# A change to a kernel

A Trainium2 kernel in raw Bass. Each change is traced through the code before it is run; then its result is given, and at the end why.

## The inputs

The reference program's inputs, by name, type and shape:

~~~text
L0_attn_x: float32 [4, 1024, 128]
L0_attn_norm_w: float32 [128]
L0_attn_conv_w: float32 [128, 1, 3]
L0_attn_conv_b: float32 [128]
L0_attn_a: float32 [128]
L0_attn_b: float32 [128]
L0_attn_mlp_norm_w: float32 [128]
L0_attn_w_gate: float32 [128, 512]
L0_attn_b_gate: float32 [512]
L0_attn_w_up: float32 [128, 512]
L0_attn_b_up: float32 [512]
L0_attn_w_down: float32 [512, 128]
L0_attn_b_down: float32 [128]
L0_ffn_gate_w: float32 [64, 128]
L0_ffn_gate_bias: float32 [64]
L0_ffn_Wg: float32 [64, 88, 128]
L0_ffn_Wu: float32 [64, 88, 128]
L0_ffn_Wd: float32 [64, 128, 88]
L0_ffn_Sg: float32 [176, 128]
L0_ffn_Su: float32 [176, 128]
L0_ffn_Sd: float32 [128, 176]
~~~

## The kernel

This version passes the check below. Parts that the changes do not touch are left out, as marked.

~~~python
from contextlib import ExitStack
import concourse.bass as bass
from concourse import mybir
F32 = mybir.dt.float32
BF16 = mybir.dt.bfloat16
I32 = mybir.dt.int32
U32 = mybir.dt.uint32
ALU = mybir.AluOpType
ACT = mybir.ActivationFunctionType
AX_X = mybir.AxisListType.X
P = 128
NB = 4
T = 1024
NT = NB * T // P
C = 512
CT = C // P
NC = NB * T // C
SC = T // C
HID = 512
NM = HID // P
E = 64
I = 88
K = 8
NG = 8
EG = E // NG
TOPG = 4
SJ = 2
ROUTED_SCALE = 2.5
RMS_EPS = 1e-6
LN_EPS = 1e-5
BIG = 1e30
GONE = -3e38
BATCHES = (3, 3, 2)
NBAT = len(BATCHES)
FIRST = [sum(BATCHES[:b]) for b in range(NBAT + 1)]
LAST = [f - 1 for f in FIRST[1:]]
ET = [n * CT * K + E for n in BATCHES]
ET0 = [sum(ET[:b]) for b in range(NBAT + 1)]
QUAD = 4
NQ = ET0[-1] // QUAD
Q0 = [e // QUAD for e in ET0]
UN = 4
SUM_AT = (15, 18, 21, 24, 26)
WT = 2
WT0 = NT - WT * (SUM_AT[0] - 1)
FILL_PARTS = 4
V_NORM, V_CW, V_CB, V_A, V_B, V_MN, V_BG, V_BU = 0, 1, 4, 5, 6, 7, 8, 8 + NM
NV = 8 + 2 * NM
M_LG, M_SS, M_YB = 0, 256, 264
H_RANK, H_CNT, H_END, H_START = 0, 256, 257, 320
GROUPS = ((0, 2), (2, 4), (4, NC))
def group_of(c):
    return max(g for g, (lo, hi) in enumerate(GROUPS) if lo <= c)
def batch_of(c):
    return max(b for b in range(NBAT) if FIRST[b] <= c)
def build(nc, x, vecs, w_gate, w_up, w_down, b_down, gate_wT, gate_bias, wgu, wd, sgu, sd, out, xs, os):
    with ExitStack() as ctx:
        def sb(name, shape, dt=F32):
            return ctx.enter_context(nc.sbuf_tensor(name, shape, dt))
        def psum(name, shape, dt=F32):
            return ctx.enter_context(nc.psum_tensor(name, shape, dt))
        def sem(name):
            return ctx.enter_context(nc.semaphore(name))
# ... lines 64 to 152 left out
        GU = psum("GU", [P, 4, 512])
        XT = psum("XT", [P, 512])
        HT = psum("HT", [P, 512])
        OT = psum("OT", [P, 512])
        MI = psum("MI", [P, 512])
# ... lines 158 to 162 left out
        s_zero = sem("s_zero")
        d_fill = [sem(f"d_fill{b}") for b in range(NBAT)]
        s_const = sem("s_const")
        s_cdve = sem("s_cdve")
# ... lines 167 to 171 left out
        s_root2 = sem("s_root2")
        s_root3 = sem("s_root3")
        s_inv3 = sem("s_inv3")
        s_ycol = sem("s_ycol")
# ... lines 176 to 180 left out
        p_yb = sem("p_yb")
# ... lines 182 to 184 left out
        p_ss2 = sem("p_ss2")
# ... lines 186 to 197 left out
        p_lg = sem("p_lg")
        s_sc = sem("s_sc")
        s_sel = sem("s_sel")
        p_rank = sem("p_rank")
# ... lines 202 to 213 left out
        s_wk = sem("s_wk")
        d_scat = [sem(f"d_scat{b}") for b in range(NBAT)]
        d_ld = [sem(f"d_ld{r}") for r in range(4)]
        d_st = [sem(f"d_st{r}") for r in range(4)]
# ... lines 218 to 236 left out
        def tiles(c):
            return range(c * CT, (c + 1) * CT)
        def span(c):
            return slice(c * CT, (c + 1) * CT)
        def ring(c):
            return slice(c % 4 * CT, (c % 4 + 1) * CT)
        def flat(ap):
            return ap.rearrange("p a b -> p (a b)")
        block = ctx.enter_context(nc.Block())
        @block.sync
        def _(sp):
            def load_x(c):
                sp.dma_start(x_all[:, span(c), :], x_t[:, span(c), :]).then_inc(d_x[c], 16)
            def fill(b, parts):
                n = ET[b] * P // parts
                for i in range(parts):
                    sp.dma_start(xs[b][i * n:(i + 1) * n, :].rearrange("(p n c) d -> p n (c d)", p=P, c=K),
                                 flat(ol[:, 0:2, :]).unsqueeze(1).to_broadcast([P, n // P // K, K * P])
                                 ).then_inc(d_fill[b], 16)
# ... lines 256 to 271 left out
            sp.dma_start(wd_sb[:, :], wd).then_inc(s_expw, 16)
            for b in range(1, NBAT):
                fill(b, FILL_PARTS)
            def load(b, q, u):
                sp.dma_start(xl[:, u % 4, :].rearrange("p (t d) -> p t d", d=P),
                             xs_t[b][:, bass.ds(q * QUAD, QUAD), :]).then_inc(d_ld[u % 4], 16)
            def store(b, q, u):
                sp.wait_ge(s_eo, q + (Q0[b] + 1))
                sp.dma_start(os_t[b][:, bass.ds(q * QUAD, QUAD), :],
                             ol[:, u % 4, :].rearrange("p (t d) -> p t d", d=P)).then_inc(d_st[u % 4], 16)
            def load_next(q):
                if q + 4 < NQ:
                    b = max(i for i in range(NBAT) if Q0[i] <= q + 4)
                    if q + 4 == Q0[b]:
                        sp.wait_ge(d_scat[b], 16 * BATCHES[b] * CT * K)
                    sp.wait_ge(p_tx, q + 1)
                    load(b, q + 4 - Q0[b], q)
            def store_last(q):
                if q >= 3:
                    b = max(i for i in range(NBAT) if Q0[i] <= q - 3)
                    store(b, q - 3 - Q0[b], q + 1)
            sp.wait_ge(s_res, NC)
            sp.wait_ge(d_scat[0], 16 * BATCHES[0] * CT * K)
            for q in range(4):
                load(0, q, q)
            for b in range(NBAT):
                for q in range(Q0[b], Q0[b] + 4):
                    load_next(q)
# ... lines 300 to 315 left out
        def _(pool):
# ... lines 317 to 334 left out
            for c in range(NC):
                pool.wait_ge(d_x[c], 16)
                g.tensor_tensor(x1r[:, span(c), :], x_all[:, span(c), :],
                                bdown_sb[:, :].unsqueeze(1).to_broadcast([P, CT, P]), ALU.add).then_inc(s_xb, 1)
            for b in range(NBAT):
                pool.wait_ge(s_x1r, FIRST[b + 1])
                pool.wait_ge(s_slot, b + 1)
                pool.wait_ge(d_fill[b], 16 * FILL_PARTS)
                for t in range(FIRST[b] * CT, FIRST[b + 1] * CT):
                    for k in range(K):
                        c = t * K + k
                        g.indirect_dma_start(
                            out=xs[b], out_offset=bass.IndirectOffsetOnAxis(ap=slots[:, c:c + 1], axis=0),
                            in_=x1r[:, t, :], in_offset=None).then_inc(d_scat[b], 16)
            for c in range(NC):
                b = batch_of(c)
                if c == FIRST[b]:
                    for r in range(4):
                        pool.wait_ge(d_st[r], 4 * Q0[b + 1])
                if c >= 2:
                    pool.wait_ge(s_acc, CT * K * (c - 1))
                for i, t in enumerate(tiles(c)):
                    for k in range(K):
                        g.indirect_dma_start(
                            out=gbuf[:, c % 2, i, k, :], out_offset=None, in_=os[b],
                            in_offset=bass.IndirectOffsetOnAxis(ap=slots[:, t * K + k:t * K + k + 1], axis=0)
                        ).then_inc(d_gat[c], 16)
        @block.tensor
        def _(pe):
            mm = nc.tensor.matmul
            tr = nc.tensor.transpose
            def transpose_x(k):
                pe.wait_ge(d_x[k], 16)
                if k >= 3:
                    pe.wait_ge(s_res, k - 2)
                elif k:
                    pe.wait_ge(s_xT, k)
                for i, t in enumerate(tiles(k)):
                    ins = tr(XT[:, i * P:(i + 1) * P], x_all[:, t, :], ident[:, :])
                ins.then_inc(p_xT, 1)
            def spread(c):
                pe.wait_ge(s_diag, c + 1)
                if c >= 2:
                    pe.wait_ge(s_sh, SJ * (c - 2) + 1)
                elif c:
                    pe.wait_ge(s_h, NM * c - 1)
                mm(GU[:, 0, :], ones[:, :], diag, start=True, stop=True).then_inc(p_rs, 1)
            def transpose_y(k):
                pe.wait_ge(s_yr, k + 1)
                if k >= 2:
                    pe.wait_ge(s_v, k - 1)
                elif k:
                    pe.wait_ge(s_yT, k)
                for i in range(CT):
                    ins = tr(OT[:, i * P:(i + 1) * P], yr[:, i * P:(i + 1) * P], ident[:, :])
                ins.then_inc(p_yT, 1)
            def neighbour(k):
                if k < NC and k % SC < SC - 1:
                    pe.wait_ge(s_ycol, k // SC + 1)
                    mm(MI[:, M_YB:M_YB + 1], x_all[:, (k + 1) * CT, :], ycol[:, :], start=True,
                       stop=True).then_inc(p_yb, 1)
            def square_sums(k):
                pe.wait_ge(s_sq2, k + 1)
                for i in range(CT):
                    ins = mm(MI[:, M_SS + i:M_SS + i + 1], x2q[:, i * P:(i + 1) * P], ones[:, 0:1], start=True,
                             stop=True)
                ins.then_inc(p_ss2, 1)
            def mlp_block(c, m):
                pe.wait_ge(s_z, c + 1)
                if m >= 2:
                    pe.wait_ge(s_h, NM * c + m - 1)
                elif m and c >= 2:
                    pe.wait_ge(s_sh, SJ * (c - 1))
                mm(GU[:, 2 * (m % 2), :], wgate_sb[:, m * P:(m + 1) * P], zT, start=True, stop=True)
                if m == 1 and c:
                    logits(c - 1)
                mm(GU[:, 2 * (m % 2) + 1, :], wup_sb[:, m * P:(m + 1) * P], zT, start=True, stop=True).then_inc(p_gu, 1)
            def mlp_base(c):
                if c + 1 < NC:
                    pe.wait_ge(s_yT, c + 2)
                else:
                    pe.wait_ge(s_v, c)
                for i in range(CT):
                    tok = slice(i * P, (i + 1) * P)
                    mm(OT[:, tok], x2T[:, c % 2, tok], ident[:, :], start=(i == 0), stop=False, skip_group_check=True)
            def mlp_down(c, m):
                pe.wait_ge(s_h, NM * c + m + 1)
                for i in range(CT):
                    tok = slice(i * P, (i + 1) * P)
                    ins = mm(OT[:, tok], h_sb[:, m, tok], wdown_sb[:, m, :], start=False, stop=(m == NM - 1),
                             skip_group_check=True)
                if m == NM - 1:
                    ins.then_inc(p_dn, 1)
            def transpose_x1(c, k):
                pe.wait_ge(s_x1r, c + 1)
                if k < NC:
                    pe.wait_ge(s_xT, k + 1)
                else:
                    pe.wait_ge(s_res, c)
                for i, t in enumerate(tiles(c)):
                    ins = tr(XT[:, i * P:(i + 1) * P], x1r[:, t, :], ident[:, :])
                ins.then_inc(p_x1, 1)
            def logits(c):
                pe.wait_ge(s_x1T, c + 1)
                for i in range(CT):
                    ins = mm(MI[:, M_LG + i * E:M_LG + (i + 1) * E], x1T[:, i * P:(i + 1) * P], gatew_sb[:, :],
                             start=True, stop=True)
                ins.then_inc(p_lg, 1)
            def ranks(c):
                b = batch_of(c)
                pe.wait_ge(s_sel, c + 1)
                if c:
                    pe.wait_ge(s_key, c)
                if b and c == FIRST[b]:
                    pe.wait_ge(s_woff, b)
                for f in range(FIRST[b], c):
                    for t in range(f % 4 * CT, (f % 4 + 1) * CT):
                        mm(HT[:, 0:CT * E], ones_bf[:, :], sel[:, t, :].unsqueeze(1).to_broadcast([P, CT, E]),
                           start=(f == FIRST[b] and t % CT == 0), stop=False, skip_group_check=True)
                for i in range(CT - 1):
                    n = CT - 1 - i
                    mm(HT[:, (i + 1) * E:CT * E], ones_bf[:, :],
                       sel[:, c % 4 * CT + i, :].unsqueeze(1).to_broadcast([P, n, E]),
                       start=(c == FIRST[b] and i == 0), stop=False, skip_group_check=True)
                ins = mm(HT[:, 0:CT * E], before_bf[:, :], flat(sel[:, ring(c), :]), start=False, stop=True,
                         skip_group_check=True)
                if c in LAST:
                    n = BATCHES[b] * CT
                    for i in range(n):
                        t = (FIRST[b] * CT + i) % (4 * CT)
                        ins = mm(HT[0:E, H_CNT:H_CNT + 1], sel[:, t, :], ones_bf[:, 0:1], start=(i == 0),
                                 stop=(i == n - 1), skip_group_check=True)
                ins.then_inc(p_rank, 1)
            def starts(b):
                pe.wait_ge(s_nt, b + 1)
                mm(HT[:, H_START:H_START + E], ntile_bf[:, :].to_broadcast([E, P]), before_bf[0:E, 0:E], start=True,
                   stop=True)
                mm(HT[0:E, H_END:H_END + 1], before_bf[0:E, 0:E], ntile_bf[:, :], start=True, stop=False)
                mm(HT[0:E, H_END:H_END + 1], ident_bf[:, :], ntile_bf[:, :], start=False,
                   stop=True).then_inc(p_start, 1)
            def tile_experts(b):
                pe.wait_ge(s_ended, b + 1)
                mm(HT[0:1, 0:ET[b]], ones_bf[0:E, 0:1], ended[:, 0:ET[b]], start=True,
                   stop=True).then_inc(p_erow, 1)
            def shared_block(c, j, k):
                if k - 1 < NC:
                    pe.wait_ge(s_h, NM * (k - 1) + 3 + j)
                else:
                    pe.wait_ge(s_sh, SJ * (c - 1) + j + 1)
                mm(GU[0:I, 2 * j, :], sgu_sb[:, 0, j, :], x1T, start=True, stop=True)
                mm(GU[0:I, 2 * j + 1, :], sgu_sb[:, 1, j, :], x1T, start=True, stop=True).then_inc(p_sh, 1)
            def shared_down(c):
                pe.wait_ge(s_sh, SJ * (c + 1))
                for i in range(CT):
                    tok = slice(i * P, (i + 1) * P)
                    for j in range(SJ):
                        ins = mm(XT[:, tok], hs[0:I, j, tok], sd_sb[:, j, :], start=(j == 0), stop=(j == SJ - 1))
                ins.then_inc(p_sd, 1)
            def step(k):
                front, mlp, route = k < NC, 0 <= k - 1 < NC, k >= 2
                c = k - 2
                if k == 0:
                    transpose_y(1)
                if k == 1:
                    pe.wait_ge(s_mlpw, 48)
                if k == 2:
                    pe.wait_ge(s_shw, 64)
                if c - 1 in LAST:
                    starts(batch_of(c - 1))
                if mlp:
                    mlp_block(k - 1, 0)
                if route:
                    transpose_x1(c, k)
                if mlp:
                    mlp_block(k - 1, 1)
                elif route:
                    logits(c)
                if c - 1 in LAST:
                    tile_experts(batch_of(c - 1))
                if mlp:
                    mlp_block(k - 1, 2)
                if front:
                    square_sums(k)
                neighbour(k + 1)
                if mlp:
                    mlp_block(k - 1, 3)
                    mlp_base(k - 1)
                if route:
                    shared_block(c, 0, k)
                    shared_block(c, 1, k)
                if mlp:
                    for m in range(NM):
                        mlp_down(k - 1, m)
                if front:
                    spread(k)
                if k and k + 1 < NC:
                    transpose_y(k + 1)
                if route:
                    shared_down(c)
                if k + 1 < NC:
                    transpose_x(k + 1)
                if route:
                    ranks(c)
            pe.wait_ge(s_const, 2)
            transpose_x(0)
            neighbour(0)
            transpose_y(0)
            for k in range(NC + 2):
                step(k)
            starts(NBAT - 1)
            tile_experts(NBAT - 1)
            def weight_starts(q, which, size):
                return nc.values_load_multi_w_load_instructions(
                    woff[0:1, which, bass.ds(q * QUAD, QUAD)], engines=[mybir.EngineType.PE],
                    min_val=0, max_val=(E - 1) * size,
                    skip_runtime_bounds_check_because="expert numbers are clamped to E - 1")[1]
            def is_at_least(q, n):
                return not isinstance(q, int) or q >= n
            def tr_x(q, u):
                pe.wait_ge(d_ld[u % 4], (q // 4 + 1) * 16 if isinstance(q, int) else (q - u) * 4 + 16 * (u // 4 + 1))
                if is_at_least(q, 1):
                    pe.wait_ge(s_xg, q)
                for i in range(QUAD):
                    ins = tr(XT[:, i * P:(i + 1) * P], xl[:, u % 4, i * P:(i + 1) * P], ident[:, :])
                ins.then_inc(p_tx, 1)
            def gate_up(q, u):
                at = weight_starts(q, 0, 2 * I)
                if isinstance(q, int) and q == NQ - 1:
                    pe.wait_ge(s_xg, NQ)
                for i in range(QUAD):
                    r = u % 2
                    ins = mm(GU[:, 2 * r + i // 2, (i % 2) * 2 * I:(i % 2 + 1) * 2 * I], xg[:, r, i * P:(i + 1) * P],
                             wgu_sb[:, bass.ds(at[i], 2 * I)], start=True, stop=True)
                ins.then_inc(p_eg, 1)
            def tr_h(q, u):
                pe.wait_ge(s_eh, q + 1)
                if is_at_least(q, 1):
                    pe.wait_ge(s_ht, q)
                for i in range(QUAD):
                    ins = tr(HT[0:I, i * P:(i + 1) * P], eh[:, u % 2, i * I:(i + 1) * I], ident[:, :])
                ins.then_inc(p_th, 1)
            def down(q, u):
                at = weight_starts(q, 1, P)
                if isinstance(q, int) and q == NQ - 1:
                    pe.wait_ge(s_ht, NQ)
                if is_at_least(q, 1):
                    pe.wait_ge(s_eo, q)
                for i in range(QUAD):
                    ins = mm(OT[:, i * P:(i + 1) * P], hT[0:I, u % 2, i * P:(i + 1) * P],
                             wd_sb[:, bass.ds(at[i], P)], start=True, stop=True)
                ins.then_inc(p_eo, 1)
            def quad(q, u):
                if not (isinstance(q, int) and q + 2 >= NQ):
                    tr_x(q + 2, u + 2)
                if not (isinstance(q, int) and q + 1 >= NQ):
                    gate_up(q + 1, u + 1)
                tr_h(q, u)
                if not (isinstance(q, int) and q == 0):
                    down(q - 1, u + 3)
            pe.wait_ge(s_res, NC)
            pe.wait_ge(s_woff, NBAT)
            pe.wait_ge(s_expw, 32)
            tr_x(0, 0)
            tr_x(1, 1)
            gate_up(0, 0)
            for q in range(UN):
                quad(q, q)
            with pe.Fori(1, NQ // UN - 1) as i:
# ... lines 603 to 608 left out
        def _(act):
# ... lines 610 to 614 left out
            def row_squares(c):
                act.wait_ge(d_x[c], 16)
                if c >= 3:
                    act.wait_ge(s_ss1, c - 2)
                for i, t in enumerate(tiles(c)):
                    ins = f(scratch[:, c % 3, i * P:(i + 1) * P], x_all[:, t, :], ACT.Square,
                            accum_out=ss1[:, t:t + 1])
                ins.then_inc(s_ss1, 1)
            def root_x(g):
                lo, hi = GROUPS[g]
                act.wait_ge(s_ss1, hi)
                f(root[:, 0, lo * CT:hi * CT], ss1[:, lo * CT:hi * CT], ACT.Sqrt, bias=eps[:, 0:1],
                  scale=1.0 / P).then_inc(s_root1, 1)
            def root_x2(c):
                act.wait_ge(p_ss2, c + 1)
                f(root[:, 1, span(c)], MI[:, M_SS:M_SS + CT], ACT.Sqrt, bias=eps[:, 0:1],
                  scale=1.0 / P).then_inc(s_root2, 1)
            def root_v(c):
                act.wait_ge(s_mv, c + 1)
                f(root[:, 2, span(c)], mv[:, span(c), 1], ACT.Sqrt, bias=eps[:, 1:2]).then_inc(s_root3, 1)
            def norm_x(k):
                act.wait_ge(s_inv1, group_of(k) + 1)
                if k:
                    act.wait_ge(p_yT, k)
                for i, t in enumerate(tiles(k)):
                    ins = f(yr[:, i * P:(i + 1) * P], x_all[:, t, :], ACT.Copy, scale=inv[:, 0, t:t + 1])
                ins.then_inc(s_yr, 1)
            def neighbour(k):
                if k < NC and k % SC < SC - 1:
                    if k:
                        act.wait_ge(p_yb, k // SC)
                    t = (k + 1) * CT
                    act.wait_ge(s_inv1, group_of(k + 1) + 1)
                    f(ycol[:, :], ident[:, 0:1], ACT.Copy, scale=inv[:, 0, t:t + 1]).then_inc(s_ycol, 1)
            def norm_v(c):
                act.wait_ge(s_inv3, c + 1)
                for i, t in enumerate(tiles(c)):
                    ins = f(x1r[:, t, :], vr[:, i * P:(i + 1) * P], ACT.Identity, bias=nmean[:, t:t + 1],
                            scale=inv[:, 2, t:t + 1])
                ins.then_inc(s_x1r, 1)
            def take_y(k):
                act.wait_ge(p_yT, k + 1)
                if k >= 2:
                    act.wait_ge(s_x2, k - 1)
                ins = f(yT[:, k % 2, 1:C + 1], OT[:, :], ACT.Identity, scale=vec[:, V_NORM:V_NORM + 1])
                if k % SC < SC - 1:
                    act.wait_ge(p_yb, k // SC + 1)
                    ins = f(yT[:, k % 2, C + 1:C + 2], MI[:, M_YB:M_YB + 1], ACT.Identity,
                            scale=vec[:, V_NORM:V_NORM + 1])
                ins.then_inc(s_yT, 1)
            def take_x(k):
                act.wait_ge(p_xT, k + 1)
                if k >= 2:
                    act.wait_ge(p_dn, k - 1)
                f(x2T[:, k % 2, :], XT[:, :], ACT.Identity, bias=vec[:, V_CB:V_CB + 1]).then_inc(s_xT, 1)
            def silu(c, m):
                n = NM * c + m
                act.wait_ge(p_gu, n + 1)
                if m >= 2:
                    act.wait_ge(s_h, n - 1)
                elif c >= 2:
                    act.wait_ge(s_sh, SJ * (c - 2) + m + 1)
                f(sil[:, m % 2, :], GU[:, 2 * (m % 2), :], ACT.Silu, bias=vec[:, V_BG + m:V_BG + m + 1]).then_inc(s_sil, 1)
            def take_x1(c):
                act.wait_ge(p_x1, c + 1)
                if c:
                    act.wait_ge(p_sh, SJ * c)
                f(x1T, XT[:, :], ACT.Copy).then_inc(s_x1T, 1)
            def squares(k):
                act.wait_ge(s_x2, k + 1)
                f(x2q, x2T[:, k % 2, :], ACT.Square).then_inc(s_sq2, 1)
            def scores(c):
                act.wait_ge(p_lg, c + 1)
                if c:
                    act.wait_ge(s_sel, c)
                f(flat(score), MI[:, M_LG:M_LG + CT * E], ACT.Sigmoid).then_inc(s_sc, 1)
            def shared_silu(c, j, k):
                n = SJ * c + j
                act.wait_ge(p_sh, n + 1)
                if k - 1 < NC:
                    act.wait_ge(s_h, NM * (k - 1) + 3 + j)
                else:
                    act.wait_ge(s_sh, SJ * (c - 1) + j + 1)
                f(sil[0:I, j, :], GU[0:I, 2 * j, :], ACT.Silu).then_inc(s_ssil, 1)
            row_squares(0)
            row_squares(1)
            root_x(0)
            norm_x(0)
            neighbour(0)
            take_y(0)
            take_x(0)
            norm_x(1)
            row_squares(2)
            take_y(1)
            row_squares(3)
            for k in range(NC + 2):
                front, mlp, route = k < NC, 0 <= k - 1 < NC, k >= 2
                if route:
                    root_v(k - 2)
                    norm_v(k - 2)
                if front and k:
                    take_x(k)
                if route:
                    nc.scalar.preload_act_table(ACT.Sigmoid)
                    take_x1(k - 2)
                    scores(k - 2)
                if k == 1:
                    for c in range(4, NC):
                        row_squares(c)
                if mlp:
                    silu(k - 1, 0)
                    silu(k - 1, 1)
                if front:
                    squares(k)
                neighbour(k + 1)
                if mlp:
                    silu(k - 1, 2)
                    silu(k - 1, 3)
                if route:
                    shared_silu(k - 2, 0, k)
                    shared_silu(k - 2, 1, k)
                nc.scalar.preload_act_table(ACT.Sqrt)
                if front:
                    root_x2(k)
                if k < 2:
                    root_x(k + 1)
                if k and k + 1 < NC:
                    norm_x(k + 1)
                    take_y(k + 1)
            def is_at_least(q, n):
                return not isinstance(q, int) or q >= n
            def take_x(q, u):
                act.wait_ge(p_tx, q + 1)
                if is_at_least(q, 2):
                    act.wait_ge(p_eg, q - 1)
                f(xg[:, u % 2, :], XT[:, :], ACT.Copy).then_inc(s_xg, 1)
            def expert_silu(q, u):
                r = u % 2
                act.wait_ge(p_eg, q + 1)
                if is_at_least(q, 2):
                    act.wait_ge(s_eh, q - 1)
                f(eg[:, r, :].rearrange("p (a t c) -> p a t c", a=2, t=2),
                  GU[:, 2 * r:2 * r + 2, 0:4 * I].rearrange("p a (t c) -> p a t c", c=2 * I)[:, :, :, 0:I],
                  ACT.Silu).then_inc(s_eg, 1)
            def take_out(q, u):
                act.wait_ge(p_eo, q + 1)
                if not isinstance(q, int):
                    act.wait_ge(d_st[u % 4], (q - u) * 4 + 16 * (u // 4))
                elif q >= 4:
                    act.wait_ge(d_st[u % 4], 16 * (q // 4))
                f(ol[:, u % 4, :], OT[:, :], ACT.Copy).then_inc(s_eo, 1)
            def quad(q, u):
                if not (isinstance(q, int) and q + 2 >= NQ):
                    take_x(q + 2, u + 2)
                if not (isinstance(q, int) and q + 1 >= NQ):
                    expert_silu(q + 1, u + 1)
                if not (isinstance(q, int) and q == 0):
                    take_out(q - 1, u - 1)
            act.wait_ge(s_res, NC)
            for b in range(NBAT):
                act.wait_ge(d_fill[b], 16 * FILL_PARTS)
            nc.scalar.preload_act_table(ACT.Silu)
            take_x(0, 0)
            take_x(1, 1)
            expert_silu(0, 0)
            for q in range(UN):
                quad(q, q)
            with act.Fori(1, NQ // UN - 1) as i:
                for u in range(UN):
                    quad(i * UN + u, u)
            for q in range(NQ - UN, NQ):
                quad(q, q)
            take_out(NQ - 1, NQ - 1)
# ... lines 788 to 791 left out
        def _(dve):
            v = nc.vector
            done = [0]
            def then(ins):
                done[0] += 1
                ins.then_inc(dv, 1)
                dve.wait_ge(dv, done[0])
            def bc(ap, *shape):
                return ap.to_broadcast(list(shape))
            def vc(c):
                return vec[:, c:c + 1]
# ... lines 803 to 809 left out
            def inverse_x(g):
                lo, hi = GROUPS[g]
                dve.wait_ge(s_root1, g + 1)
                v.reciprocal(inv[:, 0, lo * CT:hi * CT], root[:, 0, lo * CT:hi * CT]).then_inc(s_inv1, 1)
            def inverse_v(c):
                dve.wait_ge(s_root3, c + 1)
                then(v.reciprocal(inv[:, 2, span(c)], root[:, 2, span(c)]))
                v.scalar_tensor_tensor(out=nmean[:, span(c)], in0=mv[:, span(c), 0], scalar=-1.0,
                                       in1=inv[:, 2, span(c)], op0=ALU.mult, op1=ALU.mult).then_inc(s_inv3, 1)
            def diagonal(c):
                dve.wait_ge(s_root2, c + 1)
                then(v.reciprocal(inv[:, 1, span(c)], root[:, 1, span(c)]))
                v.tensor_tensor(diag.rearrange("p (t d) -> p t d", d=P), bc(ident[:, :].unsqueeze(1), P, CT, P),
                                bc(inv[:, 1, span(c)].unsqueeze(2), P, CT, P), ALU.mult).then_inc(s_diag, 1)
            def norm2(c):
                dve.wait_ge(p_rs, c + 1)
                v.scalar_tensor_tensor(out=zT, in0=x2T[:, c % 2, :], scalar=vc(V_MN), in1=GU[:, 0, :],
                                       op0=ALU.mult, op1=ALU.mult).then_inc(s_z, 1)
            def ssm(k):
                r = k % 2
                dve.wait_ge(s_yT, k + 1)
                if k % SC:
                    v.tensor_copy(yT[:, 1, 0:1], yT[:, 0, C:C + 1])
                    then(v.tensor_tensor_scan(scan[:, r, :], bc(tanh_a[:, 0:1], P, C), yT[:, r, 1:C + 1],
                                              scan[:, 1 - r, C - 1:C], ALU.mult, ALU.add))
                else:
                    v.tensor_tensor_scan(scan[:, r, :], bc(tanh_a[:, 0:1], P, C), yT[:, r, 1:C + 1], 0.0,
                                         ALU.mult, ALU.add)
            def conv(k):
                r = k % 2
                dve.wait_ge(s_xT, k + 1)
                for j in range(3):
                    then(v.scalar_tensor_tensor(out=x2T[:, r, :], in0=yT[:, r, j:j + C], scalar=vc(V_CW + j),
                                                in1=x2T[:, r, :], op0=ALU.mult, op1=ALU.add))
                v.scalar_tensor_tensor(out=x2T[:, r, :], in0=scan[:, r, :], scalar=vc(V_B), in1=x2T[:, r, :],
                                       op0=ALU.mult, op1=ALU.add).then_inc(s_x2, 1)
            def hidden(c, m):
                n = NM * c + m
                dve.wait_ge(s_sil, n + 1)
                v.scalar_tensor_tensor(out=h_sb[:, m, :], in0=GU[:, 2 * (m % 2) + 1, :], scalar=vc(V_BU + m),
                                       in1=sil[:, m % 2, :], op0=ALU.add, op1=ALU.mult).then_inc(s_h, 1)
            def mlp_out(c):
                dve.wait_ge(p_dn, c + 1)
                dve.wait_ge(s_xb, c + 1)
                v.tensor_tensor(vr, OT[:, :], flat(x1r[:, span(c), :]), ALU.add).then_inc(s_v, 1)
                dve.wait_ge(s_v, c + 1)
                for i in range(CT):
                    ins = v.bn_stats(stats[:, i, :], vr[:, i * P:(i + 1) * P])
                then(ins)
                for i, t in enumerate(tiles(c)):
                    ins = v.bn_aggr(mv[:, t, :], stats[:, i, :])
                ins.then_inc(s_mv, 1)
# ... lines 862 to 864 left out
            def group_sums(c):
                n = CT * NG
                dve.wait_ge(s_sc, c + 1)
                then(v.tensor_tensor(choice, score, bc(gbias_sb[:, :].unsqueeze(1), P, CT, E), ALU.add))
                then(v.tensor_reduce(m1, ch4, AX_X, ALU.max))
                then(v.tensor_tensor(ta4, ch4, bc(m1.unsqueeze(2), P, n, EG), ALU.is_equal))
                v.tensor_reduce(ties, ta4, AX_X, ALU.add)
                then(v.scalar_tensor_tensor(out=tb4, in0=ta4, scalar=-BIG, in1=ch4, op0=ALU.mult, op1=ALU.add))
            def group_seconds():
                v.tensor_reduce(m2, tb4, AX_X, ALU.max)
                then(v.tensor_scalar(ties, ties, 1.5, -BIG, ALU.is_lt, ALU.mult))
                then(v.tensor_tensor(ties, ties, m1, ALU.add))
                then(v.tensor_tensor(m2, m2, ties, ALU.max))
                then(v.tensor_tensor(gs, m1, m2, ALU.add))
            def compare_groups():
                g3 = gs.rearrange("p (t g) -> p t g", g=NG)
                mine = bc(g3.unsqueeze(3), P, CT, NG, NG)
                other = bc(g3.unsqueeze(2), P, CT, NG, NG)
                ta5, tb5 = (a.rearrange("p t (g e) -> p t g e", e=NG) for a in (tab_a, tab_b))
                then(v.tensor_tensor(ta5, other, mine, ALU.is_equal))
                v.tensor_tensor(tb5, other, mine, ALU.is_gt)
                then(v.tensor_tensor(ta5, ta5, bc(lower_g[:, :, :].unsqueeze(1), P, CT, NG, NG), ALU.mult))
            def mask_groups():
                n = CT * NG
                then(v.tensor_tensor(ta4, ta4, tb4, ALU.add))
                then(v.tensor_reduce(m1, ta4, AX_X, ALU.add))
                then(v.tensor_scalar(m2, m1, TOPG - 0.5, None, ALU.is_lt))
                then(v.tensor_tensor(ch4, ch4, bc(m2.unsqueeze(2), P, n, EG), ALU.mult))
                then(v.tensor_scalar(choice, choice, 0.0, None, ALU.add))
            def choose(c):
                for i in range(CT):
                    ins = v.max(top[:, i, :], choice[:, i, :])
                then(ins)
                for i in range(CT):
                    ins = v.match_replace(out=tab_a[:, i, :], in_to_replace=top[:, i, :], in_values=choice[:, i, :],
                                          imm_value=GONE)
                then(ins)
                if c >= 4:
                    dve.wait_ge(p_rank, c)
                then(v.tensor_scalar(sel[:, ring(c), :], tab_a, GONE, None, ALU.is_equal))
                v.tensor_tensor(tab_b, sel[:, ring(c), :], score, ALU.mult).then_inc(s_sel, 1)
            def weigh(c):
                dve.wait_ge(s_sel, c + 1)
                then(v.tensor_reduce(wsum[:, 0, :], tab_b, AX_X, ALU.add))
                then(v.tensor_scalar(wsum[:, 0, :], wsum[:, 0, :], 1e-20, None, ALU.add))
                then(v.reciprocal(wsum[:, 1, :], wsum[:, 0, :]))
                then(v.tensor_scalar(wsum[:, 1, :], wsum[:, 1, :], ROUTED_SCALE, None, ALU.mult))
                v.tensor_tensor(rw[:, span(c), :], tab_b, bc(wsum[:, 1, :].unsqueeze(2), P, CT, E), ALU.mult)
            def take_ranks(c):
                dve.wait_ge(p_rank, c + 1)
                v.scalar_tensor_tensor(out=flat(key[:, span(c), :]), in0=HT[:, 0:CT * E], scalar=1.0,
                                       in1=flat(sel[:, ring(c), :]), op0=ALU.add, op1=ALU.mult).then_inc(s_key, 1)
            def count_tiles(b):
                then(v.tensor_scalar(ntile_i[:, 0:1], HT[0:E, H_CNT:H_CNT + 1], float(P - 1), None, ALU.add))
                then(v.tensor_scalar(ntile_i[:, 1:2], ntile_i[:, 0:1], P.bit_length() - 1, None,
                                     ALU.logical_shift_right))
                v.tensor_copy(ntile_bf[:, :], ntile_i[:, 1:2]).then_inc(s_nt, 1)
            def assign_slots(b):
                dve.wait_ge(p_start, b + 1)
                v.tensor_copy(tile_end[:, :], HT[0:E, H_END:H_END + 1])
                then(v.tensor_scalar(start[:, :], HT[:, H_START:H_START + E], float(P), None, ALU.mult))
                for c in range(FIRST[b], FIRST[b + 1]):
                    then(v.tensor_tensor(tab_a, sel[:, ring(c), :], bc(start[:, :].unsqueeze(1), P, CT, E), ALU.mult))
                    then(v.tensor_tensor(key[:, span(c), :], key[:, span(c), :], tab_a, ALU.add))
                    for t in tiles(c):
                        ins = v.max(keys[:, t, :], key[:, t, :])
                then(ins)
                lo, hi = FIRST[b] * CT, FIRST[b + 1] * CT
                v.tensor_scalar(slots[:, lo * K:hi * K], flat(keys[:, lo:hi, :]), -1.0, None,
                                ALU.add).then_inc(s_slot, 1)
                v.tensor_scalar(ended[:, 0:ET[b]], iota_f[:, 0:ET[b]], tile_end[:, 0:1], None,
                                ALU.is_ge).then_inc(s_ended, 1)
            def weight_columns(b):
                dve.wait_ge(p_erow, b + 1)
                row = HT[0:1, 0:ET[b]]
                v.tensor_scalar(woff[0:1, 0, ET0[b]:ET0[b + 1]], row, float(E - 1), float(2 * I), ALU.min, ALU.mult)
                v.tensor_scalar(woff[0:1, 1, ET0[b]:ET0[b + 1]], row, float(E - 1), float(P), ALU.min,
                                ALU.mult).then_inc(s_woff, 1)
            def shared_hidden(c, j):
                dve.wait_ge(s_ssil, SJ * c + j + 1)
                if c:
                    dve.wait_ge(p_sd, c)
                v.tensor_tensor(hs[0:I, j, :], GU[0:I, 2 * j + 1, :], sil[0:I, j, :], ALU.mult).then_inc(s_sh, 1)
            def shared_out(c):
                dve.wait_ge(p_sd, c + 1)
                v.tensor_tensor(flat(x_all[:, span(c), :]), XT[:, :], flat(x1r[:, span(c), :]),
                                ALU.add).then_inc(s_res, 1)
            dve.wait_ge(s_cact, 1)
            inverse_x(0)
            for k in range(NC + 2):
                front, mlp, route = k < NC, 0 <= k - 1 < NC, k >= 2
                c = k - 2
                if route:
                    inverse_v(c)
                if c >= 1:
                    shared_out(c - 1)
                if front:
                    ssm(k)
                if c >= 1:
                    take_ranks(c - 1)
                if c - 1 in LAST:
                    count_tiles(batch_of(c - 1))
                    assign_slots(batch_of(c - 1))
                if front:
                    conv(k)
                if c - 1 in LAST:
                    weight_columns(batch_of(c - 1))
                if route:
                    group_sums(c)
                if mlp:
                    hidden(k - 1, 0)
                if route:
                    group_seconds()
                if mlp:
                    hidden(k - 1, 1)
                if route:
                    compare_groups()
                if mlp:
                    hidden(k - 1, 2)
                if route:
                    mask_groups()
                if mlp:
                    hidden(k - 1, 3)
                if route:
                    choose(c)
                    shared_hidden(c, 0)
                    shared_hidden(c, 1)
                if front:
                    diagonal(k)
                if k < 2:
                    inverse_x(k + 1)
                if route:
                    weigh(c)
                if mlp:
                    mlp_out(k - 1)
                if front:
                    norm2(k)
            shared_out(NC - 1)
            take_ranks(NC - 1)
            count_tiles(NBAT - 1)
            assign_slots(NBAT - 1)
            weight_columns(NBAT - 1)
            def is_at_least(q, n):
                return not isinstance(q, int) or q >= n
            def mul_h(q, u):
                r = u % 2
                dve.wait_ge(s_eg, q + 1)
                if is_at_least(q, 2):
                    dve.wait_ge(p_th, q - 1)
                v.tensor_tensor(
                    eh[:, r, :].rearrange("p (a t c) -> p a t c", a=2, t=2),
                    GU[:, 2 * r:2 * r + 2, 0:4 * I].rearrange("p a (t c) -> p a t c", c=2 * I)[:, :, :, I:2 * I],
                    eg[:, r, :].rearrange("p (a t c) -> p a t c", a=2, t=2), ALU.mult).then_inc(s_eh, 1)
            def take_h(q, u):
                dve.wait_ge(p_th, q + 1)
                if is_at_least(q, 2):
                    dve.wait_ge(p_eo, q - 1)
                v.tensor_copy(hT[0:I, u % 2, :], HT[0:I, :]).then_inc(s_ht, 1)
            def quad(q, u):
                if not (isinstance(q, int) and q + 1 >= NQ):
                    mul_h(q + 1, u + 1)
                take_h(q, u)
            wt3 = wtab[:, :].rearrange("p (k e) -> p k e", e=E)
            def slot_weights(t, n):
                one = bass.ds(t, 1)
                v.tensor_tensor(wt3, bc(key[:, one, :], P, K, E),
                                bc(keys[:, one, :].rearrange("p a k -> p k a"), P, K, E),
                                ALU.is_equal).then_inc(s_wk, 1)
                dve.wait_ge(s_wk, n + 1)
                v.tensor_tensor(wt3, wt3, bc(rw[:, one, :], P, K, E), ALU.mult).then_inc(s_wk, 1)
                dve.wait_ge(s_wk, n + 2)
                v.tensor_reduce(wk[:, bass.ds(t * K, K)], wt3, AX_X, ALU.add).then_inc(s_wk, 1)
                dve.wait_ge(s_wk, n + 3)
            def add_row(t, k):
                c, i = t // CT, t % CT
                v.scalar_tensor_tensor(
                    out=x_all[:, t, :], in0=gbuf[:, c % 2, i, k, :], scalar=wk[:, t * K + k:t * K + k + 1],
                    in1=x_all[:, t, :], op0=ALU.mult, op1=ALU.add).then_inc(s_acc, 1)
            def add_round(c, k):
                if k == 0:
                    dve.wait_ge(d_gat[c], 16 * CT * K)
                else:
                    dve.wait_ge(s_acc, CT * K * c + CT * k)
                for t in tiles(c):
                    add_row(t, k)
            def last_norm(c):
                dve.wait_ge(s_acc, CT * K * (c + 1))
                for i, t in enumerate(tiles(c)):
                    ins = v.bn_stats(cst[:, i, :], x_all[:, t, :])
                then(ins)
                for i, t in enumerate(tiles(c)):
                    ins = v.bn_aggr(cmv[:, t, :], cst[:, i, :])
                ins.then_inc(s_cmv, 1)
                dve.wait_ge(s_csd, c + 1)
                then(v.reciprocal(csd[:, 1, span(c)], csd[:, 0, span(c)]))
                for t in tiles(c):
                    ins = v.tensor_scalar(x_all[:, t, :], x_all[:, t, :], cmv[:, t, 0:1], csd[:, 1, t:t + 1],
                                          ALU.subtract, ALU.mult)
                ins.then_inc(s_out, 1)
# ... lines 1064 to 1074 left out
            for c, turn in enumerate(SUM_AT):
                for k in range(K):
                    quad(turn * UN + k, turn * UN + k)
                    add_round(c, k)
                if c + 1 < len(SUM_AT) and turn + 2 < SUM_AT[c + 1]:
                    with dve.Fori(turn + 2, SUM_AT[c + 1]) as i:
                        for u in range(UN):
# ... lines 1082 to 1088 left out
def kernel(**inputs):
# ... lines 1090 to 1113 left out
    aps = {n: nc.dram_tensor(n + "_dram", v.shape, mybir.dt.from_np(v.dtype), kind="ExternalInput").ap()
           for n, v in ins.items()}
    out = nc.dram_tensor("out_dram", (NB, T, P), F32, kind="ExternalOutput").ap()
    xs = [nc.dram_tensor(f"xs{b}_dram", (ET[b] * P, P), F32, kind="Internal").ap() for b in range(NBAT)]
    os = [nc.dram_tensor(f"os{b}_dram", (ET[b] * P, P), F32, kind="Internal").ap() for b in range(NBAT)]
# ... lines 1119 to 1122 left out
~~~

## The check

Each version is built for the chip and then run in the instruction-level simulator with its race detector on. The run must end, and the outputs must be finite and agree with the reference within bounds. A version can fail by a data race, a semaphore race, a deadlock, NaN or inf, wrong values, a read of memory that it has not written, or a refusal by the build. The simulator fills memory that was never written with NaN and refuses most reads of bytes that still belong to an earlier tile.

## Change 1, to the kernel above

~~~diff
--- before.py
+++ after.py
@@ -391,10 +391,14 @@
             def neighbour(k):
                 if k < NC and k % SC < SC - 1:
                     pe.wait_ge(s_ycol, k // SC + 1)
+                    if k >= 3:
+                        pe.wait_ge(s_sc, k - 2)
                     mm(MI[:, M_YB:M_YB + 1], x_all[:, (k + 1) * CT, :], ycol[:, :], start=True,
                        stop=True).then_inc(p_yb, 1)
             def square_sums(k):
                 pe.wait_ge(s_sq2, k + 1)
+                if k >= 2:
+                    pe.wait_ge(s_sc, k - 1)
                 for i in range(CT):
                     ins = mm(MI[:, M_SS + i:M_SS + i + 1], x2q[:, i * P:(i + 1) * P], ones[:, 0:1], start=True,
                              stop=True)
@@ -406,8 +410,6 @@
                 elif m and c >= 2:
                     pe.wait_ge(s_sh, SJ * (c - 1))
                 mm(GU[:, 2 * (m % 2), :], wgate_sb[:, m * P:(m + 1) * P], zT, start=True, stop=True)
-                if m == 1 and c:
-                    logits(c - 1)
                 mm(GU[:, 2 * (m % 2) + 1, :], wup_sb[:, m * P:(m + 1) * P], zT, start=True, stop=True).then_inc(p_gu, 1)
             def mlp_base(c):
                 if c + 1 < NC:
@@ -491,7 +493,7 @@
                         ins = mm(XT[:, tok], hs[0:I, j, tok], sd_sb[:, j, :], start=(j == 0), stop=(j == SJ - 1))
                 ins.then_inc(p_sd, 1)
             def step(k):
-                front, mlp, route = k < NC, 0 <= k - 1 < NC, k >= 2
+                front, mlp, route = k < NC, 0 <= k - 1 < NC, 2 <= k < NC + 2
                 c = k - 2
                 if k == 0:
                     transpose_y(1)
@@ -499,25 +501,25 @@
                     pe.wait_ge(s_mlpw, 48)
                 if k == 2:
                     pe.wait_ge(s_shw, 64)
+                if route:
+                    transpose_x1(c, k)
+                if mlp:
+                    mlp_block(k - 1, 0)
+                    mlp_block(k - 1, 1)
+                if route:
+                    logits(c)
+                if c >= 1:
+                    ranks(c - 1)
+                if mlp:
+                    mlp_block(k - 1, 2)
                 if c - 1 in LAST:
                     starts(batch_of(c - 1))
                 if mlp:
-                    mlp_block(k - 1, 0)
-                if route:
-                    transpose_x1(c, k)
-                if mlp:
-                    mlp_block(k - 1, 1)
-                elif route:
-                    logits(c)
-                if c - 1 in LAST:
-                    tile_experts(batch_of(c - 1))
-                if mlp:
-                    mlp_block(k - 1, 2)
+                    mlp_block(k - 1, 3)
+                neighbour(k + 1)
                 if front:
                     square_sums(k)
-                neighbour(k + 1)
                 if mlp:
-                    mlp_block(k - 1, 3)
                     mlp_base(k - 1)
                 if route:
                     shared_block(c, 0, k)
@@ -525,6 +527,8 @@
                 if mlp:
                     for m in range(NM):
                         mlp_down(k - 1, m)
+                if c - 1 in LAST:
+                    tile_experts(batch_of(c - 1))
                 if front:
                     spread(k)
                 if k and k + 1 < NC:
@@ -533,16 +537,12 @@
                     shared_down(c)
                 if k + 1 < NC:
                     transpose_x(k + 1)
-                if route:
-                    ranks(c)
             pe.wait_ge(s_const, 2)
             transpose_x(0)
             neighbour(0)
             transpose_y(0)
-            for k in range(NC + 2):
+            for k in range(NC + 3):
                 step(k)
-            starts(NBAT - 1)
-            tile_experts(NBAT - 1)
             def weight_starts(q, which, size):
                 return nc.values_load_multi_w_load_instructions(
                     woff[0:1, which, bass.ds(q * QUAD, QUAD)], engines=[mybir.EngineType.PE],
@@ -714,10 +714,10 @@
                     norm_v(k - 2)
                 if front and k:
                     take_x(k)
-                if route:
-                    nc.scalar.preload_act_table(ACT.Sigmoid)
+                if mlp:
+                    nc.scalar.preload_act_table(ACT.Silu)
+                if route:
                     take_x1(k - 2)
-                    scores(k - 2)
                 if k == 1:
                     for c in range(4, NC):
                         row_squares(c)
@@ -727,6 +727,10 @@
                 if front:
                     squares(k)
                 neighbour(k + 1)
+                if route:
+                    nc.scalar.preload_act_table(ACT.Sigmoid)
+                    scores(k - 2)
+                    nc.scalar.preload_act_table(ACT.Silu)
                 if mlp:
                     silu(k - 1, 2)
                     silu(k - 1, 3)
@@ -951,8 +955,8 @@
                                 ALU.add).then_inc(s_res, 1)
             dve.wait_ge(s_cact, 1)
             inverse_x(0)
-            for k in range(NC + 2):
-                front, mlp, route = k < NC, 0 <= k - 1 < NC, k >= 2
+            for k in range(NC + 3):
+                front, mlp, route = k < NC, 0 <= k - 1 < NC, 2 <= k < NC + 2
                 c = k - 2
                 if route:
                     inverse_v(c)
@@ -961,32 +965,30 @@
                 if front:
                     ssm(k)
                 if c >= 1:
+                    choose(c - 1)
+                if front:
+                    conv(k)
+                if mlp:
+                    hidden(k - 1, 0)
+                    hidden(k - 1, 1)
+                if c >= 1:
                     take_ranks(c - 1)
                 if c - 1 in LAST:
                     count_tiles(batch_of(c - 1))
+                if c >= 1:
+                    weigh(c - 1)
+                if c - 1 in LAST:
                     assign_slots(batch_of(c - 1))
-                if front:
-                    conv(k)
-                if c - 1 in LAST:
-                    weight_columns(batch_of(c - 1))
                 if route:
                     group_sums(c)
                 if mlp:
-                    hidden(k - 1, 0)
+                    hidden(k - 1, 2)
                 if route:
                     group_seconds()
                 if mlp:
-                    hidden(k - 1, 1)
+                    hidden(k - 1, 3)
                 if route:
                     compare_groups()
-                if mlp:
-                    hidden(k - 1, 2)
-                if route:
-                    mask_groups()
-                if mlp:
-                    hidden(k - 1, 3)
-                if route:
-                    choose(c)
                     shared_hidden(c, 0)
                     shared_hidden(c, 1)
                 if front:
@@ -994,16 +996,13 @@
                 if k < 2:
                     inverse_x(k + 1)
                 if route:
-                    weigh(c)
+                    mask_groups()
                 if mlp:
                     mlp_out(k - 1)
                 if front:
                     norm2(k)
-            shared_out(NC - 1)
-            take_ranks(NC - 1)
-            count_tiles(NBAT - 1)
-            assign_slots(NBAT - 1)
-            weight_columns(NBAT - 1)
+                if c - 1 in LAST:
+                    weight_columns(batch_of(c - 1))
             def is_at_least(q, n):
                 return not isinstance(q, int) or q >= n
             def mul_h(q, u):
~~~

### Trace

1. The diff in order.
 - PE `neighbour`: new wait `s_sc >= k-2` for k>=3 (bank MI, column M_YB).
 - PE `square_sums`: new wait `s_sc >= k-1` for k>=2 (MI, M_SS).
 - PE `mlp_block`: `logits(c - 1)` removed from inside it (MI, M_LG).
 - PE `step`: `route` bounded; `ranks`, `starts` and `tile_experts` (HT) move, and `neighbour` now precedes `square_sums`. The loop runs to NC+3 and the tail calls go.
 - ACT: `scores` moves between `neighbour` and `silu(k-1, 2)`, with table preloads around it.
 - DVE: `choose`, `take_ranks` and `weigh` shift by one step; `mask_groups` moves late; `weight_columns` goes last; the tail calls are absorbed by step 10. Touched: `choice`, `score`, `tab_a`, `tab_b`, `sel`, `key`, HT.

2. Constants: C=512, CT=4, NC=8, SC=2, FIRST=[0,3,6,8], LAST=[2,5,7]. With c=k-2, `ranks(c-1)` runs at k=3..10. `c - 1 in LAST` holds at k=5, 8 and 10. At k=10 `route` is false on PE and DVE, so no ninth `logits` or `group_sums` is issued. Every chunk is served once: s_sel, s_key and p_rank end at 8, and s_woff at 3. ACT still stops at k=9, and step 10 needs nothing new from it.

3. Can PE write MI while ACT reads it? At step k PE issues `logits(c)`, then `neighbour(k+1)`, then `square_sums(k)`. `scores(c)` reads M_LG and raises s_sc to k-1. `neighbour(k+1)` with k+1>=3 waits for (k+1)-2 = k-1, and `square_sums(k)` waits for k-1. At k=3 both values are 2, so both follow `scores(1)`. At k=2 `neighbour(3)` returns early since 3%2=1, and `square_sums(2)` waits for s_sc 1. At k=7 `square_sums(7)` waits for 6, which `scores(5)` gives.

4. The reversed pair: `neighbour(k+1)` now writes before the sums. `root_x2(k)` waits `p_ss2 >= k+1`, raised by the later matmuls, so it cannot overlap the neighbour write. `root_x2(k-1)` is finished because `spread(k-1)` waited for s_diag. The MI read in `take_y(k-1)` precedes ACT's `neighbour(k+1)`, which raises s_ycol, and the ScalarE queue is strict FIFO by the Trainium skill's PSUM page. This closes the pair.

5. Does `logits(c)` meet an older MI reader? It waits `s_x1T >= c+1`. `take_x1(c)` follows `take_y(k)`, `root_x2(k-1)` and `scores(c-1)` on ACT. At k=9 it is `logits(7)` after `take_x1(7)`. Ordered.

6. Is there a wait cycle at k=3? PE's `transpose_x1(1)` needs `norm_v` and `take_x(3)`; mlp blocks 0 and 1 and `logits(1)` follow. `ranks(0)` waits s_sel 1. DVE reaches `choose(0)` after `inverse_v(1)`, `shared_out(0)` and `ssm(3)`, whose inputs come from step 2 or the start of ACT step 3. Then come `conv(3)` and `hidden` 0 and 1, fed by the first two `silu` calls.

7. `take_ranks(0)` waits p_rank 1, and PE `ranks(0)` precedes blocks 2 and 3. `group_sums(1)` waits s_sc 2. ACT `scores(1)` needs p_lg 2, s_sel 1, and the issue of `squares(3)`, which waits for `conv(3)`; all come earlier on DVE or PE. Block 2 needs hidden 0 and block 3 needs hidden 1, both before `group_sums`. `square_sums(3)` needs only `scores(1)` and `squares(3)`. No cycle.

8. LAST at k=5: `count_tiles(0)` raises s_nt before DVE waits for p_start. PE reaches `starts(0)` after block 2, which needs only hidden 0. `assign_slots` raises s_ended, needed by PE `tile_experts(0)` after `mlp_down`. `spread(5)` follows, then `norm2(5)`, then `weight_columns(0)`. PE does not wait for s_woff until step 6, in `ranks(3)`. At k=8 the same order holds with no front. At k=10 PE goes `ranks(7)`, `starts(2)`, `tile_experts(2)`, matching DVE.

9. HT hazards: `starts` waits s_nt, after `take_ranks` and `count_tiles` have read HT. `tile_experts` waits s_ended, after the H_END and H_START reads. The next `ranks` at FIRST waits `s_woff >= b`, and others wait `s_key >= c`. `tr_h(0)` comes after PE's `s_woff >= NBAT`. No bank is shared at one time.

10. Accumulation in HT: each `ranks` starts with a start flag at its first matmul, and `H_CNT` begins its own group afterwards. By the skill's PSUM page that flag clears bits, not data, so rank values stay readable by `take_ranks`. The group bodies are unchanged.

11. Is `score` overwritten while live? `scores(c)` waits `s_sel >= c`, raised by the last instruction of `choose(c-1)`, which is the final reader of the old score. `weigh(c-1)` uses `tab_b` only.

12. `choice` is written by `mask_groups` at step k-1 and read by `choose` at step k, before `group_sums` rewrites it. `tab_b` from `choose(c-1)` is read by `weigh(c-1)`; the intervening `conv`, `hidden`, `take_ranks` and `count_tiles` name neither table. `assign_slots` uses `tab_a` after `weigh`. Between `compare_groups` and `mask_groups`, only hs and `diag` are written under their own names.

13. The `sel` ring: `choose(4)` runs at k=7, waits p_rank 4 (`ranks(3)`, k=6), and overwrites ring 0. `assign_slots(0)` read that at k=5. `choose(6)` overwrites ring 2 at k=9, after batch 0. `weigh` waits on `dve.wait_ge(s_sel, c + 1)`, and the other chained DVE results in `choose` and `weigh` pass through `then`.

14. GU: block 2 waits for hidden 0, `shared_block` for hidden 2 and 3, and `spread(k)` for s_sh 2(k-2)+1. At k=9 `shared_block(7,j)` waits s_sh 13 and 14. The relative order of these GU users is unchanged.

15. Tables: `preload_act_table(ACT.Silu)` follows `scores` before `silu(k-1, 2)` and, at k=9, before `shared_silu`. Sqrt is loaded before the roots.

16. End of the front: `shared_out(7)` now raises s_res to 8 before `choose(7)` and `weigh(7)`, where `weigh(7)` used to come first. SP may then load `xl`. Could `xl` share bytes with `choice`, `score` or `tab_b`? The definitions are left out (cut), so this is not decided. PE expert work also waits s_woff 3, raised after all of step 10, and the first `gbuf` gather needs stores that depend on it. In printed names nothing overlaps.

17. Weighing: no printed line gives a race, cycle or wrong value. The riskiest new access is PE writing M_YB and M_SS beside ACT's read of M_LG, closed by `pe.wait_ge(s_sc, k - 1)` and its neighbour twin. The remaining doubt is an unseen alias in step 10 or across steps. The forecast is a pass.

Verdict before the run: it passes the check (chance of passing: 77 in 100).

### Result

The version passed the check.

## Why change 1 passed

A near version failed with a data race:

~~~text
PsumBankConflict: PSUM bank conflict (core 0): Activation READ(MI) and the earlier PE WRITE(MI) both use PSUM bank 7, partitions 0-31, and nothing orders them: the earlier instruction is PE instruction #35 and engine Activation is only synchronized with PE instructions through #34.
Prior Instruction I-2145 :  PE Matmult wait:S[s_ycol]>=2 out=[dt.float32@MI_set+264:[[512, 128], [1, 1]]] in=[dt.float32@ycol_set:[[1, 128], [1, 1]], dt.float32@x_all_set+1536:[[4096, 128], [1, 128]]] start_tensor_calc=True stop_tensor_calc=True tile_size=(128, 128) tile_position=(0, 0)  update:S[p_yb]++1
[cut]
~~~

From that version to this one:

~~~diff
--- before.py
+++ after.py
@@ -392,4 +392,6 @@
                 if k < NC and k % SC < SC - 1:
                     pe.wait_ge(s_ycol, k // SC + 1)
+                    if k >= 3:
+                        pe.wait_ge(s_sc, k - 2)
                     mm(MI[:, M_YB:M_YB + 1], x_all[:, (k + 1) * CT, :], ycol[:, :], start=True,
                        stop=True).then_inc(p_yb, 1)
@@ -515,7 +517,7 @@
                 if mlp:
                     mlp_block(k - 1, 3)
+                neighbour(k + 1)
                 if front:
                     square_sums(k)
-                neighbour(k + 1)
                 if mlp:
                     mlp_base(k - 1)
~~~

The place most easily broken is bank MI, where PE's one-column `neighbour` matmul can meet ACT's `root_x2` read.

In the near version `square_sums(k)` came before `neighbour(k + 1)`. The message shows a matmul to column 264 that waits `S[s_ycol]>=2`, which is `neighbour(2)` in step 1. ACT was synchronized only through PE instruction #34, and this matmul is #35. The ACT read is cut; it is likely `root_x2(1)`, which `act.wait_ge(p_ss2, c + 1)` releases once `square_sums(1)` is done.

The kernel before the change had the same order, but `mlp_block(k - 1, 3)` followed both. ACT's `silu(k - 1, 3)` waited on its `p_gu` before `root_x2(k)`. The change moves that block ahead, so the cover is lost. Issuing `neighbour(k + 1)` first puts it under the `p_ss2` wait, since matmuls complete in program order (TensorE page of the Trainium skill).

The earlier position exposes `scores`. `s_ycol` does not cover it, because ACT's `neighbour` precedes `scores`. `pe.wait_ge(s_sc, k - 2)` closes this: `neighbour(4)` waits for 2, after `scores(1)`. No run of a version with the earlier position but without that wait is shown.

The rule, from the message and the skill's PSUM page, is that two engines' accesses to one bank and quadrant need an order even at different columns.

On a chip. No chip run of this version is shown, and a pass in the simulator leaves that open.

The trace in hindsight. The forecast was right. Step 4 decided it: `root_x2(k)` waits on `p_ss2`, "raised by the later matmuls", so the neighbour write is complete first. Step 3 correctly closed the `scores` read with the `s_sc` waits.

Step 1 is false where it says that `take_ranks` shifts by one step: the step called `take_ranks(c - 1)` before the change and still does, and the call only moves later within the step. Step 12 is false where it says "only hs and `diag` are written": `diagonal` also writes `inv[:, 1, span(c)]`. No conclusion depended on either.

Step 16 left a possible alias of `xl` with the routing tables open, because the definitions are left out. The pass shows no such fault in the simulated run.

To carry over. When a block whose semaphore another engine waits on moves ahead of a PSUM write on the same queue, check whether that wait was what ordered the write against the other engine's read of the bank, and count every column of the bank as shared.
